# A change to a kernel

A Trainium2 kernel in raw Bass. Each change is traced through the code before it is run; then its result is given, and at the end why.

## The inputs

The reference program's inputs, by name, type and shape:

~~~text
x: float32 [32, 64, 1024]
itok_B_0_23: int32 [32]
itok_B_0_7: int32 [32]
L0_cond_W: float32 [1024, 1024]
L0_cond_b: float32 [1024]
L0_cond_lora_As: float32 [32, 1024, 16]
L0_cond_lora_Bs: float32 [32, 16, 1024]
L0_attn_wq: float32 [1024, 4096]
L0_attn_wk: float32 [1024, 1024]
L0_attn_wv: float32 [1024, 1024]
L0_attn_wo: float32 [4096, 1024]
L0_cond2_W: float32 [1024, 1024]
L0_cond2_Wr: float32 [8, 1024]
L0_cond2_A: float32 [8, 16, 1024]
L0_cond2_B: float32 [8, 1024, 16]
L0_ffn_base_w: float32 [1024, 1024]
L0_ffn_base_b: float32 [1024]
L0_ffn_A: float32 [64, 1024]
L0_ffn_B: float32 [16, 1024, 64]
L0_ffn_router_w: float32 [16, 1024]
~~~

## The kernel

This version passes the check below. Parts that the changes do not touch are left out, as marked.

~~~python
from contextlib import ExitStack
import numpy as np
import concourse.bass as bass
from concourse import mybir
F32 = mybir.dt.float32
F32R = mybir.dt.float32r
I32 = mybir.dt.int32
U32 = mybir.dt.uint32
ALU = mybir.AluOpType
ACT = mybir.ActivationFunctionType
AX = mybir.AxisListType
P = 128
D = 1024
KC = D // P
# ... lines 15 to 19 left out
TT = TOK // NT
# ... lines 21 to 56 left out
T_WO = len(W1_ORDER)
T_AR = T_WO + OKB * KC
# ... lines 59 to 91 left out
def build(nc, x, ids1, ids2, b1, A1, B1, wq, wk, wv, wo, W2, B2, Wf, bf, arf, wr2, tw, consts,
          gates_d, m_d, c2_d, o_d, ws_d, out):
    assert D == TOK and KC == TB
    with ExitStack() as ctx:
# ... lines 96 to 221 left out
        prod = sem("prod")
# ... lines 223 to 225 left out
        cb_sum = sem("cb_sum")
# ... lines 227 to 233 left out
        ws_out = sem("w_sums_out")
# ... lines 235 to 253 left out
        l_hi = sem("lora_hi")
        l_lo = sem("lora_lo")
# ... lines 256 to 260 left out
        c2_lo = sem("c2_lo")
        rexp = sem("route_exp")
        gates_in_sb = sem("gates_tok")
        hg_in = sem("hg_in")
        hf_in = sem("hf_in")
        g_prod = sem("g_prod")
        g_hi = sem("g_hi")
        g_split = sem("g_split")
        held = {e.engine: sem(f"held_{n}") for n, e in (("sp", nc.sync), ("pe", nc.tensor))}
        ident = CT[:, C_ID:C_ID + P]
        iota = CT[:, C_IOTA:C_IOTA + EF]
        block = ctx.enter_context(nc.Block())
        def view(t, n, lo=0, hi=None):
            v = t.rearrange("p (n m) -> p n m", n=n)
            return v[:, :, lo:hi] if hi is not None else v
        def hold(eng):
            eng.sem_inc(held[eng.engine], 1)
        def m_all_out(eng):
            for r in range(4):
                eng.wait_ge(m_out[r], 16 * (KC // 4 + (r == 0)))
        def chunk_of(tensors, k, t=None):
            a = (k % 4) * TOK + (0 if t is None else t * NT)
            return tensors[k // 4][:, a:a + (TOK if t is None else NT)]
        def o_lows(s, tensors=None):
            return (OLP if tensors is None else tensors)[2 * s:2 * s + 2]
        def tile_no(hf, i):
            return hf * T_N + i
        def pool_no(hf, i):
            return hf * T_POOL + i
        def dve_no(hf, i):
            return hf * T_DVE + i - T_POOL
        def raw_count(hf, i):
            loaded = [n for h in range(hf + 1) for n in range(i + 1 if h == hf else T_N)
                      if n != T_AR and n % 2 == i % 2]
            return 16 * len(loaded)
        def pair_no(hf, g, qd):
            return (hf * NKV + g) * QUADS + qd
        def q_done(n, i):
            return n * 7 + i + 1
        def quad_at(n, k):
            return n * 7 + k + 1
        def pair_count(n, h):
            gg, qd = divmod(n, QUADS)
            if h == 0 and gg >= NKV:
                return 16 * (4 * NKV + 3 * (gg - NKV) + 1 + qd)
            return 16 * (4 * gg + 2 + qd)
        def rotated_at(gg, qd, i):
            return 10 * gg + (0, 2, 6)[qd] + i + 1
        def qbase(hf):
            return hf * Q_N
# ... lines 311 to 319 stand in the diff
            return (i + 1) % 2
        def v_cols(t, m):
            return VX[t][:, m * 2 * P:(m + 1) * 2 * P].rearrange("p (s b k) -> p b s k", s=2, b=2)
        def o_lo_at(hf, kb, i):
            return (hf * OKB + kb) * 16 - 4 * (2 * hf + min(kb, 2)) + i + 1
        def o_parts(kb, m):
            if kb + 1 == OKB:
                return range(0)
            if kb == 0:
                return range((0, 4, 7, 10, 13)[m - 11], (4, 7, 10, 13, 16)[m - 11]) if m >= 11 else range(0)
            return range(2 * (m - 8), 2 * (m - 7)) if m >= 8 else range(0)
        def wo_q(kb, j, t):
            if kb == 0 and j < 2:
                return Q_WO + 2 * t + j
            return Q_WO + (kb * KC + j) * TT + t
        def wo_order(kb):
            jt = [(j, t) for j in range(KC) for t in range(TT)]
            return [(0, 0), (1, 0), (0, 1), (1, 1)] + jt[4:] if kb == 0 else jt
        @block.sync
        def _(sp):
            for t in range(TT):
                sp.sem_inc(out_done[t], 16)
            sp.dma_start(CT[:], consts).then_inc(ident_in, 16)
            sp.dma_start(ES[:], arf).then_inc(small_in, 16)
            def load_wf(t, k):
                a = k * D + t * NT
                sp.dma_start(X1[:, a:a + NT], Wf[:, a:a + NT]).then_inc(wf_in[t][k], 16)
            def load_w2(i):
                sp.dma_start(view(RAW[fold_buf(i)][:], KC),
                             W2.rearrange("(k p) n -> p k n", p=P)[:, :, i * P:(i + 1) * P]
                             ).then_inc(fold_in[fold_buf(i)], 16)
            load_w2(0)
            for k in range(KC):
                load_wf(0, k)
            load_w2(1)
            for k in range(KC):
                load_wf(1, k)
            sp.dma_start(view(AR32[:], KC, M_AF, M_AR), view(wr2, KC)).then_inc(const_in, 16)
            sp.dma_start(B1C[:], b1).then_inc(const_in, 16)
            sp.dma_start(BFC[:], bf).then_inc(const_in, 16)
            sp.dma_start(ID1[:], ids1.rearrange("(a b) -> a b", a=1)).then_inc(const_in, 16)
            for s in range(2):
                sp.dma_start(LID[s * SEQ:(s + 1) * SEQ, :],
                             ids2[s:s + 1, :].to_broadcast([SEQ, HALVES * TB])).then_inc(const_in, 16)
            def adapter(hf, n):
                return sp.value_load(ID1[0:1, hf * (BATCH // HALVES) + n:hf * (BATCH // HALVES) + n + 1],
                                     min_val=0, max_val=SLOTS - 1)
            def load_a1(hf, lo=0, hi=TT * SPT):
                for n in range(lo, hi):
                    t, n8 = n // SPT, n % SPT
# ... lines 370 to 376 left out
                                 ).then_inc(x_in[t][k], 16)
            def load_tile(hf, i, src):
                sp.dma_start(RAW[i % 2][:] if i < T_WO or i >= T_AR else view(RAW[i % 2][:], KC), src
                             ).then_inc(raw_in[i % 2], 16)
            for i in range(2, KC + 3):
                if i == 3:
                    load_x(0, 0)
                if 5 <= i <= KC:
                    sp.wait_ge(const_in, 16 * 6)
                    sp.wait_ge(fold_taken, 4)
                    load_a1(0, 4 * (i - 5), 4 * (i - 5) + 4)
                sp.wait_ge(fold_w, i - 1)
                sp.wait_ge(fold_prod, 3 * (i - 2) + 1)
                if i < KC:
                    load_w2(i)
                elif i == KC:
                    sp.dma_start(RAW[fold_buf(i)][:], B2).then_inc(fold_in[fold_buf(i)], 16)
                else:
                    load_tile(0, i - KC - 1, tw[TW_W + W1_ORDER[i - KC - 1][0]])
            def load_w1(hf, n):
                if n >= 2:
                    sp.wait_ge(w_lo, pool_no(hf, n - 2) + 1)
                elif hf:
                    sp.wait_ge(w_lo_d, dve_no(hf - 1, T_N - 2 + n) + 1)
                load_tile(hf, n, tw[TW_W + W1_ORDER[n][0]])
            def load_b1(hf, t, cols):
                for n8 in range(SPT):
                    m = adapter(hf, t * SPT + n8)
                    sp.dma_start(B1S[n8 * RANK1:(n8 + 1) * RANK1, cols], B1[bass.ds(m * RANK1, RANK1), cols]
                                 ).then_inc(b1_in, 16)
            def load_pair(n, hf, g, qd):
                dst = RAWP[:].rearrange("p (k m) -> p k m", k=KC)
                for h in range(2):
                    ks = slice(4 * h, 4 * h + 4)
                    if g == 0 and qd == 0:
                        sp.wait_ge(w_lo, pool_no(hf, T_WO - 2 + h) + 1)
                    elif h == 0 and hf == 0:
                        sp.wait_ge(s_sum, 4 * (n - 1) + 4)
                    elif h == 0:
                        sp.wait_ge(s_lo, 7 * (n - 1) + 1)
                    else:
                        sp.wait_ge(s_lo, 7 * (n - 1) + 6)
                    wide = 2 if hf == 0 or h == 1 else 1
                    if qd == QD_KV:
                        for s, w in enumerate((wk, wv)[:wide]):
                            sp.dma_start(dst[:, ks, s * P:(s + 1) * P],
                                         w.rearrange("(k p) n -> p k n", p=P)[:, ks, g * P:(g + 1) * P]
                                         ).then_inc(pair_in[h], 16)
                    else:
                        c = (g * GQ + 2 * (qd - 1)) * HD
# ... lines 427 to 433 stand in the diff
            def store_sums(n):
                sp.wait_ge(s_sum, 4 * n + 4)
                for k in range(4):
                    sp.dma_start(ws_d[n, k], WT[k][:]).then_inc(ws_out, 16)
            def load_sums(n, first):
                m = n - NKV * QUADS
                if first:
                    sp.wait_ge(ws_out, 64 * NKV * QUADS)
                for k, count in ((1, 3), (0, 4), (3, 5), (2, 7)):
                    if not first:
                        sp.wait_ge(s_lo, 7 * (n - 1) + count)
                    elif k == 1:
                        sp.wait_ge(cb_lo, C_N + C_AT["t1", 0])
                    elif k == 3:
                        sp.wait_ge(prod, qbase(1) + Q_WO)
                    sp.dma_start(WT[k][:], ws_d[m, k]).then_inc(ws_in[k], 16)
            def load_wo(hf, n):
                if n < 2:
                    sp.wait_ge(s_lo, 7 * (pair_no(hf, NKV - 1, QD_23)) + 7)
                else:
                    sp.wait_ge(w_lo, pool_no(hf, T_WO + n - 2) + 1)
                kb, j = n // KC, n % KC
                load_tile(hf, T_WO + n, wo.rearrange("(k p) n -> p k n", p=P)[:, kb * KC:(kb + 1) * KC,
                                                                              j * P:(j + 1) * P])
            def load_o(hf, kb):
                sp.wait_ge(o_stored, 16 * 4 * (hf * NKV + 2 * kb + 2))
                if kb == 0:
                    sp.wait_ge(qprod, q_done(pair_no(hf, NKV - 1, QD_23), 3))
                elif kb == 1:
                    sp.wait_ge(o_stored, 16 * 4 * (hf + 1) * NKV)
                    sp.wait_ge(qprod, q_done(pair_no(hf, NKV - 1, QD_23), 6))
                else:
                    sp.wait_ge(prod, qbase(hf) + wo_q(kb - 2, KC - 1, TT - 1) + 1)
                for c in range(KC):
                    sp.dma_start(chunk_of(o_lows(kb % 2, OWP), c), o_d[kb * KC + c]).then_inc(o_in[c], 16)
            def load_x1(hf):
                sp.wait_ge(qprod, q_done(pair_no(hf, NKV - 1, QD_23), 6))
                for j in range(KC):
                    sp.dma_start(X1[:, j * TOK:(j + 1) * TOK], x[hf * KC + j]).then_inc(x1_in[j], 16)
            for hf in range(HALVES):
                q_base = qbase(hf)
                sp.wait_ge(fold_prod, 3 * (KC + 1))
                if hf:
                    sp.wait_ge(prod, q_base)
                load_x(hf, 1)
                load_w1(hf, 2)
                for t in range(TT):
                    sp.wait_ge(out_done[t], hf * (16 * KC) + 16)
                load_b1(hf, 0, slice(0, D))
                for n in range(3, T_WO):
# ... lines 484 to 546 left out
        def _(pe):
# ... lines 548 to 552 left out
            def main(q, s, xh, xl, start=True, stop=True, m=P, chunk=lambda k: None):
                for k in range(KC):
                    chunk(k)
                    ws = slice(k * P, k * P + m)
                    mm = three(PJ[q % 4][0:m, :], WH[s][:, ws], WL[s][:, ws], xh(k), xl(k),
                               start and k == 0, stop and k == KC - 1)
                return mm
            def flat(tensor, t):
                return lambda k: tensor[:, k * TOK + t * NT:k * TOK + (t + 1) * NT]
            def parts(tensors, t):
                return lambda k: chunk_of(tensors, k, t)
            def tiled(tensor):
                return lambda k: tensor[:, k * NT:(k + 1) * NT]
            pe.wait_ge(small_in, 16)
            def fold_bank(q):
                if q >= 4:
                    pe.wait_ge(fold_taken, q - 3)
            for i in range(KC + 1):
                fold_bank(3 * i)
                pe.wait_ge(fold_in[fold_buf(i)], 16 * (i // 2 + 1))
                for k in range(KC):
                    mm = pe.matmul(PJ[3 * i % 4][:, 0:M_AF], RAW[fold_buf(i)][:, k * P:(k + 1) * P],
                                   ES[:, k * M_AF:(k + 1) * M_AF], start=(k == 0), stop=(k == KC - 1))
                mm.then_inc(fold_prod, 1)
                pe.wait_ge(fold_w, i + 1)
                hold(pe)
                for t in range(D // NT):
                    fold_bank(3 * i + 1 + t)
                    def chunk(k):
                        if i == 0:
                            pe.wait_ge(fold_split, t * KC + k + 1)
                    main(3 * i + 1 + t, fold_buf(i), flat(XH, t), parts(XLP, t), chunk=chunk).then_inc(fold_prod, 1)
            for hf in range(HALVES):
                q_base = qbase(hf)
                def tile_ready(i):
                    if i < T_POOL:
                        pe.wait_ge(w_lo, pool_no(hf, i) + 1)
                    else:
                        pe.wait_ge(w_lo_d, dve_no(hf, i) + 1)
                    hold(pe)
                def bank_free(q):
                    if q_base + q >= 4:
                        pe.wait_ge(taken, q_base + q + 1)
                def c_main(n, chunk=lambda k: None):
                    j, t = W1_ORDER[n]
                    q = QN[f"c{j}.{t}"]
                    tile_ready(T_W1 + n)
                    bank_free(q)
                    mm = main(q, n % 2, tiled(XTH[t]), tiled(XTL[t]), stop=False, chunk=chunk)
                    if n < 2:
                        mm.then_inc(first_used, 1)
                def c_lora(n):
                    j, t = W1_ORDER[n]
                    pe.wait_ge(l_lo, lora_no(hf, n))
                    hold(pe)
                    three(PJ[QN[f"c{j}.{t}"] % 4][:], B1H[n % 3][:], B1L[:, j * P:(j + 1) * P], HMH[:],
                          HML[:, t * NT:(t + 1) * NT], False, True).then_inc(prod, 1)
                def h_lora(t):
                    q = QN[f"h{t}"]
                    bank_free(q)
                    for k in range(KC):
                        ws = slice(t * D + k * P, t * D + (k + 1) * P)
                        mm = three(PJ[q % 4][:], AH[:, ws], AL[:, ws], tiled(XTH[t])(k), tiled(XTL[t])(k),
                                   k == 0, k == KC - 1)
                    mm.then_inc(prod, 1)
                pe.wait_ge(xt_lo, xt_no(hf, 0, KC - 1))
                pe.wait_ge(fold_taken, 3 * (KC + 1) - 1)
                hold(pe)
                c_main(0)
                pe.wait_ge(fold_taken, 3 * (KC + 1))
                c_main(1)
                pe.wait_ge(a_lo, hf + 1)
                hold(pe)
                h_lora(0)
                c_main(2)
                for n in range(3):
                    c_lora(n)
                for n in range(3, T_WO):
                    if n == 4:
                        pe.wait_ge(xt_lo, xt_no(hf, 1, KC - 1))
                        hold(pe)
                        h_lora(1)
                    c_main(n)
                    c_lora(n)
                def product(n, i, first):
                    name, bank = BLOCKS[i], (7 * n + i) % 4
                    gg, qd = divmod(n, QUADS)
                    pg, pq = divmod(n - 1, QUADS)
                    pe.wait_ge(s_lo, 7 * n + LOS[i])
                    if i < 4 and first:
                        pe.wait_ge(taken, q_base + Q_WO - 4 + i + 1 + 4)
                    elif i == 0:
                        pe.wait_ge(quad_in, quad_at(n - 1, A_U3))
                    elif i in (1, 2) and not first and pq == QD_KV:
                        pe.wait_ge(quad_in, quad_at(n - 1, (A_C22, A_C21)[i - 1]))
                    elif i in (1, 2, 3) and not first:
                        pe.wait_ge(rs_in, rotated_at(pg, pq, 1 if pq == QD_KV else i))
                    elif i == 4:
                        pe.wait_ge(p1_in, n + 1)
                    elif i == 5:
                        pe.wait_ge(rs_in, rotated_at(gg, qd, 0))
                    elif i == 6:
                        pe.wait_ge(quad_in, quad_at(n, A_U2))
                    hold(pe)
                    for k in range(4):
                        if first:
                            pe.wait_ge(cb_lo, hf * C_N + C_AT[name, k])
# ... lines 660 to 752 left out
                tile_ready(T_WO)
                tile_ready(T_WO + 1)
# ... lines 755 to 779 left out
                for kb in range(OKB):
                    s = kb % 2
                    for j in range(2 if kb == 0 else 0, KC):
                        tile_ready(T_WO + kb * KC + j)
# ... lines 784 to 887 left out
        def _(act):
# ... lines 889 to 917 left out
                    x_hi(0, 0, 2 * (i - 4) + 1)
                if i == KC:
                    act.wait_ge(fold_prod, 3 * KC)
                    tile_hi(0, 0)
                act.wait_ge(fold_taken, 3 * (i + 1))
                rows = MT[:, (i % 4) * D:(i % 4 + 1) * D]
                if i < KC:
                    act.dma_start(m_d.rearrange("o p (k n) -> k p o n", k=KC)[i], view(rows, KC)
                                  ).then_inc(m_out[i % 4], 16)
                else:
                    act.dma_start(c2_d, rows).then_inc(m_out[i % 4], 16)
            act.wait_ge(const_in, 16 * 6)
            act.wait_ge(fold_prod, 3 * (KC + 1))
            tile_hi(0, 1)
            for hf in range(HALVES):
                q_base = qbase(hf)
                def is_prod(q):
                    act.wait_ge(prod, q_base + q + 1)
                act.wait_ge(a_in, 16 * TT * SPT * (hf + 1))
                if hf:
                    act.wait_ge(prod, qbase(hf))
                act.copy(AH[:], AWS[hf][:]).then_inc(a_hi, 1)
                if hf == 0:
                    m_all_out(act)
                def c_hi(j):
                    is_prod(QN[f"c{j}.0"])
                    dst = CBH["b11" if j < 4 else "b21"][:, (j % 4) * NT:(j % 4 + 1) * NT]
                    act.activation(dst, PJ[QN[f"c{j}.0"] % 4][:], ACT.Identity, bias=B1C[:, j:j + 1]
                                   ).then_inc(cb_hi, 1)
                for n in range(2):
                    act.wait_ge(first_used, 2 * hf + n + 1)
                    tile_hi(hf, n + 2)
                    for k in range(4 * n, 4 * n + 4):
                        x_hi(hf, 1, k)
                def hm_high(t):
                    act.wait_ge(taken, q_base + QN[f"h{t}"] + 1 + 4)
                    if t:
                        act.wait_ge(prod, q_base + QN["c7.0"] + 1)
                    act.copy(HMH[:], HM[:, t * NT:(t + 1) * NT]).then_inc(l_hi, 1)
                def b1_high(n):
                    j, t = W1_ORDER[n]
                    act.wait_ge(b1_in, 16 * SPT * (3 * hf + 1 + (0 if t == 0 else 1 + (j >= 4))))
                    if n >= 3:
                        pj, pt = W1_ORDER[n - 3]
                        act.wait_ge(prod, q_base + QN[f"c{pj}.{pt}"] + 1)
                    elif hf:
                        act.wait_ge(gates_in_sb, 2 * hf)
                    act.copy(B1H[n % 3][:], B1S[:, j * P:(j + 1) * P]).then_inc(l_hi, 1)
                hm_high(0)
                b1_high(0)
# ... lines 968 to 980 stand in the diff
                    if i < 2:
                        act.wait_ge(pair_in[i], pair_count(n, i))
                    if g0:
                        act.wait_ge(prod, q_base + Q_WO - (1 if i < 2 else 0))
                        if i == 6:
                            act.wait_ge(cb_lo, hf * C_N + C_AT["t2", 3])
                    else:
                        act.wait_ge(qprod, q_done(n - 1, i))
                    src = {0: raw3[:, 0:4, 0:P], 1: raw3[:, 4:8, 0:P], 2: view(WT[1][:], 4), 4: view(WT[0][:], 4),
                           3: view(WT[3][:], 4), 5: raw3[:, 4:8, P:2 * P], 6: view(WT[2][:], 4)}[i]
                    sums = {2: 2, 4: 1, 3: 3 if g0 else 4, 6: 4 if g0 else 3}
                    if i in sums and hf == 0:
                        act.wait_ge(s_sum, 4 * n + sums[i])
                    elif i in sums:
                        k = {2: 1, 4: 0, 3: 3, 6: 2}[i]
                        act.wait_ge(ws_in[k], 16 * (n - NKV * QUADS + 1))
                    act.copy(view(SH[i][:], 4), src).then_inc(s_hi, 1)
                for j in range(4):
# ... lines 999 to 1005 stand in the diff
                    q = QN[f"c{j + 4}.1"]
                    is_prod(q)
                    xs = slice(j * NT, (j + 1) * NT)
                    act.activation(CBH["b22"][:, xs], PJ[q % 4][:], ACT.Identity, bias=B1C[:, j + 4:j + 5]
                                   ).then_inc(cb_hi, 1)
                    if j == 3:
                        s_high(pair_no(hf, 0, 0), 2)
# ... lines 1013 to 1019 stand in the diff
                def p1_copy(n):
                    act.wait_ge(qprod, q_done(n, PR_1))
                    if n:
                        act.wait_ge(quad_in, quad_at(n - 1, A_C12))
                    act.copy(X0[:], QB[(7 * n + PR_1) % 4][:]).then_inc(p1_in, 1)
                def exps(v):
                    act.wait_ge(nmax_in, v + 1)
                    for c in range(8):
                        r = (v % 2) * 8 + c
                        ss = SM[v % 2][:, c * SEQ:(c + 1) * SEQ]
                        ins = act.activation(ss, ss, ACT.Exp, bias=NMX[:, r:r + 1], scale=SM_SCALE,
                                             accum_out=SUM[:, r:r + 1])
                    ins.then_inc(exp_in, 1)
                def p_out(v):
                    gg, p, t = v // 4, v // 2 % 2, v % 2
                    act.wait_ge(p_turned, v + 1)
                    if gg:
                        act.wait_ge(pv_done, 4 * (gg - 1) + 2 * t + 2)
                    act.copy(view(PT[t][:], 2, p * 2 * P, (p + 1) * 2 * P), view(TBK, 2)).then_inc(pt_in, 1)
                def v_out(gg):
                    act.wait_ge(v_turned, gg + 1)
                    if gg:
                        act.wait_ge(pv_done, 4 * gg)
                    act.copy(VV[:], TP[0][:]).then_inc(v_in, 1)
                def o_out(gg, t, hb):
                    w = 4 * gg + 2 * t + hb
                    act.wait_ge(pv_done, w + 1)
                    if w:
                        act.wait_ge(o_stored, 16 * w)
                    for b in range(2):
                        ins = act.copy(view(OS_[:], GQ, b * P, (b + 1) * P), view(OB[b], GQ))
                    ins.then_inc(o_taken, 1)
                    act.wait_ge(o_taken, w + 1)
                    head = (gg % NKV) * GQ
                    c = t * NT + hb * (NT // 2)
                    act.dma_start(o_d.rearrange("h p n -> p h n")[:, head:head + GQ, c:c + NT // 2],
                                  view(OS_[:], GQ)).then_inc(o_stored, 16)
                last = pair_no(hf, NKV - 1, QD_23)
                last_gg = hf * NKV + NKV - 1
                def o_high(kb, i):
                    t, c = i // KC, i % KC
                    act.wait_ge(o_in[c], 16 * (hf * OKB + kb + 1))
                    if kb == 1:
                        act.wait_ge(pv_done, 4 * (last_gg + 1))
                    s = kb % 2
                    act.copy(OH[s][:, c * TOK + t * NT:c * TOK + (t + 1) * NT], chunk_of(o_lows(s, OWP), c, t)
                             ).then_inc(o_hi, 1)
                n0 = pair_no(hf, 0, 0)
                for i in (3, 5, 6):
                    s_high(n0, i)
                for g in range(NKV):
                    gg = hf * NKV + g
                    for qd in range(QUADS):
                        n = pair_no(hf, g, qd)
                        more = not (g == NKV - 1 and qd == QD_23)
                        for i in range(7):
# ... lines 1076 to 1110 left out
                            if not more:
                                if i == 2:
                                    act.wait_ge(qprod, q_done(last, 1))
                                    tile_hi(hf, T_WO)
                                if i == 3:
                                    act.wait_ge(qprod, q_done(last, 3))
                                    tile_hi(hf, T_WO + 1)
# ... lines 1118 to 1122 left out
                for kb in range(OKB):
                    for j in range(KC):
                        n = kb * KC + j
                        for t in range(TT):
# ... lines 1127 to 1147 left out
                            if t == TT - 1 and n + 2 < OKB * KC:
                                tile_hi(hf, T_WO + n + 2, wo_q(kb, j, t))
# ... lines 1150 to 1192 left out
                act.copy(H2H[:], H2[:]).then_inc(c2_hi, 1)
                c2_high(0)
                for s in range(KC):
                    if s < KC - 1:
                        tile_hi(hf, T_B + s + 1, Q_O - 1 if s == 0 else Q_O + TT * (s - 1) + 1)
                    if s < KC - 1:
                        c2_high(s + 1)
                    if s:
                        store(s - 1)
                    if hf + 1 < HALVES and s == KC - 1:
                        tile_hi(hf + 1, 0, Q_O + TT * (KC - 2) + 1 - Q_N)
                    if hf + 1 < HALVES and 3 <= s < 7:
                        x_hi(hf + 1, 0, 2 * (s - 3))
                        x_hi(hf + 1, 0, 2 * (s - 3) + 1)
                if hf + 1 < HALVES:
                    tile_hi(hf + 1, 1, Q_O + TT * (KC - 1) + 1 - Q_N)
                store(KC - 1)
        @block.gpsimd
        def _(pool):
            def tile_lo(hf, i):
                pool.wait_ge(w_hi, tile_no(hf, i) + 1)
                pool.tensor_tensor(WL[i % 2][:], RAW[i % 2][:], WH[i % 2][:].bitcast(F32), ALU.subtract
                                   ).then_inc(w_lo, 1)
            for hf in range(HALVES):
                q_base = qbase(hf)
                tile_lo(hf, 0)
                tile_lo(hf, 1)
                for n in range(2, T_WO):
                    tile_lo(hf, n)
                raw3 = RAWP[:].rearrange("p (k m) -> p k m", k=KC)
                a11, a12 = raw3[:, 0:4, 0:P], raw3[:, 4:8, 0:P]
                a21, a22 = raw3[:, 0:4, P:2 * P], raw3[:, 4:8, P:2 * P]
                s1, s2, s4, s3 = (view(WT[k][:], 4) for k in range(4))
                for n in range(pair_no(hf, 0, 0), pair_no(hf, 0, 0) + NKV * QUADS):
                    first = n == pair_no(hf, 0, 0)
                    def low(i, src, count):
                        pool.wait_ge(s_hi, 7 * n + count)
                        pool.tensor_tensor(view(SL[i][:], 4), src, view(SH[i][:].bitcast(F32), 4), ALU.subtract
                                           ).then_inc(s_lo, 1)
                    if hf:
                        low(0, a11, 1)
                        low(1, a12, 2)
                        low(2, s2, 3)
                        low(4, s1, 4)
                        low(3, s3, 5)
                        low(5, a22, 6)
                        low(6, s4, 7)
                        continue
                    if first:
# ... lines 1242 to 1263 stand in the diff
                        low(3, s3, 5)
                        pool.tensor_tensor(s4, a12, s2, ALU.subtract).then_inc(s_sum, 1)
                        low(5, a22, 6)
                        pool.wait_ge(s_sum, 4 * n + 4)
                        low(6, s4, 7)
                        continue
                    pool.tensor_tensor(s4, a12, s2, ALU.subtract).then_inc(s_sum, 1)
                    low(4, s1, 4)
                    pool.tensor_tensor(s3, a11, a21, ALU.subtract).then_inc(s_sum, 1)
                    pool.wait_ge(s_sum, 4 * n + 4)
                    low(3, s3, 5)
                    low(5, a22, 6)
                    low(6, s4, 7)
                def o_low(kb, i):
                    t, c = i // KC, i % KC
                    s = kb % 2
                    pool.wait_ge(o_hi, (hf * OKB + kb) * 16 + i + 1)
                    pool.tensor_tensor(chunk_of(o_lows(s), c, t), chunk_of(o_lows(s, OWP), c, t),
                                       OH[s][:, c * TOK + t * NT:c * TOK + (t + 1) * NT].bitcast(F32), ALU.subtract
                                       ).then_inc(o_lo, 1)
                tile_lo(hf, T_WO)
                tile_lo(hf, T_WO + 1)
                for i in range(KC + 4):
                    o_low(0, i)
                for kb in range(OKB):
                    for j in range(KC):
                        n = kb * KC + j
                        if n + 2 < OKB * KC:
                            tile_lo(hf, T_WO + n + 2)
                        for i in (*o_parts(kb, 2 * j), *o_parts(kb, 2 * j + 1)):
                            if kb or i < KC + 4:
                                o_low(kb + 1, i)
                pool.wait_ge(w_hi, tile_no(hf, T_AR) + 1)
                pool.tensor_tensor(view(WL[0][:], KC, 0, M_AR), view(AR32[:], KC),
                                   view(WH[0][:].bitcast(F32), KC, 0, M_AR), ALU.subtract).then_inc(w_lo, 1)
                pool.wait_ge(hf_in, hf + 1)
                for c in range(KC):
                    pool.wait_ge(comb_in[c // 2], hf * 64 + 64)
                    pool.tensor_tensor(chunk_of(GP, c), chunk_of(GP, c), HF[:], ALU.mult).then_inc(g_prod, 1)
        @block.vector
        def _(dve):
            dve.sem_inc(taken, 4)
            def wf_lo(t, k):
                dve.wait_ge(fold_hi, 2 + t * (KC + 1) + k)
                a = k * D + t * NT
                dve.tensor_tensor(chunk_of(XLP, k, t), X1[:, a:a + NT], XH[:, a:a + NT].bitcast(F32), ALU.subtract
                                  ).then_inc(fold_split, 1)
            def w2_lo(i):
                dve.wait_ge(fold_hi, (1, KC + 2)[i] if i < 2 else WF_N + 1 + i)
# ... lines 1313 to 1357 left out
                if i >= 5:
                    x_lo(0, 0, 2 * (i - 5))
                    x_lo(0, 0, 2 * (i - 5) + 1)
                for n in range(3):
                    take(i, n)
            for hf in range(HALVES):
                q_base = qbase(hf)
                s_base = hf * STEP_N + 3
                steps[0] = 0
                def is_prod(q):
                    dve.wait_ge(prod, q_base + (q + 1))
                dve.wait_ge(a_hi, hf + 1)
                dve.tensor_tensor(AL[:], AWS[hf][:], AH[:].bitcast(F32), ALU.subtract).then_inc(a_lo, 1)
                def h_mask(t):
                    q = QN[f"h{t}"]
                    dve.wait_ge(out_done[t], hf * (16 * KC) + 16)
                    is_prod(q)
                    dve.tensor_tensor(view(HM[:, t * NT:(t + 1) * NT], SPT), view(PJ[q % 4][:], SPT),
                                      CT[:, C_LORA:C_LORA + SPT].unsqueeze(2).to_broadcast([P, SPT, SEQ]),
                                      ALU.mult).then_inc(taken, 1)
                def c_raw(name, j, dst):
                    q = QN[name]
                    is_prod(q)
                    dve.tensor_scalar(dst, PJ[q % 4][:], B1C[:, j:j + 1], None, ALU.add).then_inc(taken, 1)
                    return q_base + q + 1 + 4
                def cb_low(name, k, src):
                    xs = slice(k * NT, (k + 1) * NT)
                    dve.wait_ge(cb_hi, hf * C_N + C_AT[name, k])
                    dve.tensor_tensor(CBL[name][:, xs], src, CBH[name][:, xs].bitcast(F32), ALU.subtract
                                      ).then_inc(cb_lo, 1)
                def hm_low(t):
                    dve.wait_ge(l_hi, masked_no(hf, t))
                    ts = slice(t * NT, (t + 1) * NT)
                    dve.tensor_tensor(HML[:, ts], HM[:, ts], HMH[:].bitcast(F32), ALU.subtract).then_inc(l_lo, 1)
                def b1_low(n):
                    js = slice(W1_ORDER[n][0] * P, (W1_ORDER[n][0] + 1) * P)
                    dve.wait_ge(l_hi, lora_no(hf, n))
                    dve.tensor_tensor(B1L[:, js], B1S[:, js], B1H[n % 3][:].bitcast(F32), ALU.subtract
                                      ).then_inc(l_lo, 1)
                h_mask(0)
                hm_low(0)
                b1_low(0)
                b1_low(1)
                b1_low(2)
                for k in range(KC):
                    x_lo(hf, 1, k)
                for j in range(KC):
                    if j == 4:
                        h_mask(1)
                    name = "b11" if j < 4 else "b21"
# ... lines 1408 to 1426 stand in the diff
                    cb_low("b22", j, CE[1][:])
                    dve.wait_ge(cb_sum, cs + 1)
                    dve.tensor_tensor(CE[1][:], CE[1][:], CR[j][:], ALU.subtract).then_inc(cb_sum, 1)
                    dve.wait_ge(cb_sum, cs + 3)
                    dve.tensor_tensor(CR[j + 4][:], CR[j + 4][:], CE[1][:], ALU.subtract).then_inc(cb_sum, 1)
                    cb_low("t1", j, CR[j][:])
                    cb_low("t3", j, CE[0][:])
                    cb_low("t2", j, CE[1][:])
                    dve.wait_ge(cb_sum, cs + 4)
                    cb_low("t4", j, CR[j + 4][:])
                hd2 = HD // 2
                cos = CT[:, C_COS:C_COS + SEQ].unsqueeze(1).to_broadcast([P, SPT, SEQ])
                def rotate(src, dst, turn):
                    if turn > 1:
                        dve.wait_ge(rotated, turn - 1)
                    s3 = view(src, SPT)
                    dve.tensor_tensor(view(dst, SPT), s3, cos, ALU.mult)
                    for a, b in ((0, hd2), (hd2, 0)):
                        sin = CT[b:b + hd2, C_SIN:C_SIN + SEQ].unsqueeze(1).to_broadcast([hd2, SPT, SEQ])
                        ins = dve.tensor_tensor(view(RS[a:a + hd2, :], SPT), s3[b:b + hd2], sin, ALU.mult)
                    ins.then_inc(rs_in, 1)
                    dve.wait_ge(rs_in, turn)
                    dve.tensor_tensor(dst, dst, RS[:], ALU.add).then_inc(rotated, 1)
                def head_slot(gg, qd, r, t):
                    if qd == QD_KV:
                        if gg:
                            dve.wait_ge(scores, 4 * (gg - 1) + 3 + t)
                        return K[:, t * NT:(t + 1) * NT]
                    unit = 4 * gg + (0 if qd == QD_23 else -2) + t + 1
                    if unit > 0:
                        dve.wait_ge(scores, unit)
                    return Q[r][t][:]
                def mask(v):
                    dve.wait_ge(scores, v + 1)
                    if v >= 2:
                        dve.wait_ge(p_turned, v - 1)
                    ms = slice((v % 2) * 8, (v % 2 + 1) * 8)
                    m = CT[:, C_MASK:C_MASK + SEQ].unsqueeze(1).to_broadcast([P, 8, SEQ])
                    dve.tensor_tensor(view(SM[v % 2][:], 8), view(SCB, 8), m, ALU.add).then_inc(s_masked, 1)
                    dve.wait_ge(s_masked, v + 1)
                    dve.tensor_reduce(MX[:, ms], view(SM[v % 2][:], 8), AX.X, ALU.max).then_inc(max_in, 1)
                    dve.wait_ge(max_in, v + 1)
                    dve.tensor_scalar(NMX[:, ms], MX[:, ms], -SM_SCALE, None, ALU.mult).then_inc(nmax_in, 1)
                def normalise(v):
                    ms = slice((v % 2) * 8, (v % 2 + 1) * 8)
                    dve.wait_ge(exp_in, v + 1)
                    dve.reciprocal(RCP[:, ms], SUM[:, ms]).then_inc(rcp_in, 1)
                    dve.wait_ge(rcp_in, v + 1)
                    dve.tensor_tensor(view(SM[v % 2][:], 8), view(SM[v % 2][:], 8),
                                      RCP[:, ms].unsqueeze(2).to_broadcast([P, 8, SEQ]), ALU.mult
# ... lines 1477 to 1770 left out
~~~

## The check

Each version is built for the chip and then run in the instruction-level simulator with its race detector on. The run must end, and the outputs must be finite and agree with the reference within bounds. A version can fail by a data race, a semaphore race, a deadlock, NaN or inf, wrong values, a read of memory that it has not written, or a refusal by the build. The simulator fills memory that was never written with NaN and refuses most reads of bytes that still belong to an earlier tile.

## Change 1, to the kernel above

~~~diff
--- before.py
+++ after.py
@@ -311,9 +311,9 @@
         def xt_no(hf, t, k):
             return (hf * TT + t) * KC + k + 1
         def lora_no(hf, n):
-            return hf * (T_WO + TT) + n + 2 + (n >= KC)
+            return hf * (T_WO + TT) + n + 2 + (n > KC)
         def masked_no(hf, t):
-            return hf * (T_WO + TT) + 1 + t * (KC + 1)
+            return hf * (T_WO + TT) + 1 + t * (KC + 2)
         def c2_no(hf, s):
             return hf * (KC + 1) + s + 2
         def fold_buf(i):
@@ -427,7 +427,7 @@
                         sp.dma_start(dst[:, ks, 0:wide * P],
                                      wq.rearrange("(k p) n -> p k n", p=P)[:, ks, c:c + wide * HD]
                                      ).then_inc(pair_in[h], 16)
-                    if h == 0 and n and hf == 0:
+                    if h == (1 if n == 1 else 0) and n and hf == 0:
                         store_sums(n - 1)
                 if hf:
                     load_sums(n, g == 0 and qd == 0)
@@ -968,13 +968,13 @@
                 b1_high(1)
                 b1_high(2)
                 for n in range(KC):
+                    if n == KC - 1:
+                        hm_high(1)
                     c_hi(n)
                     if n >= 2:
                         tile_hi(hf, n + 2, QN[f"c{n}.0"])
-                    if n + 3 < KC:
+                    if n + 3 <= KC:
                         b1_high(n + 3)
-                hm_high(1)
-                b1_high(KC)
                 raw3 = RAWP[:].rearrange("p (k m) -> p k m", k=KC)
                 def s_high(n, i):
                     g0 = n == pair_no(hf, 0, 0)
@@ -999,7 +999,10 @@
                     n = KC + 2 * j
                     if n + 2 < T_WO:
                         tile_hi(hf, n + 2, QN[f"c{j}.1"])
-                    b1_high(n + 1)
+                    if j == 0:
+                        b1_high(n + 1)
+                    if n + 2 < T_WO:
+                        b1_high(n + 2)
                     if j == 3:
                         s_high(pair_no(hf, 0, 0), 0)
                         s_high(pair_no(hf, 0, 0), 1)
@@ -1013,7 +1016,7 @@
                         s_high(pair_no(hf, 0, 0), 4)
                     if n + 3 < T_WO:
                         tile_hi(hf, n + 3, QN[f"c{j + 4}.1"])
-                        b1_high(n + 2)
+                        b1_high(n + 3)
                     for i, (name, src) in enumerate((("t1", CR[j]), ("t3", CE[0]), ("t2", CE[1]), ("t4", CR[j + 4]))):
                         act.wait_ge(cb_sum, hf * 16 + 4 * j + i + 1)
                         act.copy(CBH[name][:, xs], src[:]).then_inc(cb_hi, 1)
@@ -1242,22 +1245,24 @@
                         pool.wait_ge(cb_lo, hf * C_N + C_AT["t1", 0])
                     else:
                         pool.wait_ge(s_lo, 7 * n)
-                        pool.wait_ge(ws_out, 64 * n)
+                    early = first or n == 1
                     for h in range(2):
                         pool.wait_ge(pair_in[h], pair_count(n, h))
-                    if first:
-                        low(0, a11, 1)
-                        low(1, a12, 2)
+                        if early:
+                            low(h, (a11, a12)[h], h + 1)
+                    if not first:
+                        pool.wait_ge(ws_out, 64 * n)
                     pool.tensor_tensor(s1, a21, a22, ALU.add).then_inc(s_sum, 1)
                     pool.wait_ge(s_sum, 4 * n + 1)
                     pool.tensor_tensor(s2, s1, a11, ALU.subtract).then_inc(s_sum, 1)
-                    if not first:
+                    if not early:
                         low(0, a11, 1)
                         low(1, a12, 2)
                     pool.wait_ge(s_sum, 4 * n + 2)
                     low(2, s2, 3)
                     if first:
                         pool.wait_ge(prod, q_base + Q_WO)
+                        pool.wait_ge(cb_sum, hf * 16 + 16)
                         pool.tensor_tensor(s3, a11, a21, ALU.subtract).then_inc(s_sum, 1)
                         low(4, s1, 4)
                         pool.wait_ge(s_sum, 4 * n + 3)
@@ -1408,19 +1413,22 @@
                     dve.wait_ge(cb_hi, hf * C_N + C_AT[name, j % 4])
                     dve.wait_ge(taken, c_raw(f"c{j}.0", j, CR[j][:]))
                     cb_low(name, j % 4, CR[j][:])
-                    if j + 3 < KC:
+                    if j + 3 <= KC:
                         b1_low(j + 3)
-                hm_low(1)
-                b1_low(KC)
+                    if j == KC - 2:
+                        hm_low(1)
                 for j in range(4):
                     if j:
                         dve.wait_ge(cb_lo, hf * C_N + C_AT["t2", j - 1])
                     c_raw(f"c{j}.1", j, CE[0][:])
-                    b1_low(KC + 2 * j + 1)
+                    if j == 0:
+                        b1_low(KC + 1)
+                    if j < 3:
+                        b1_low(KC + 2 * j + 2)
                     dve.wait_ge(cb_hi, hf * C_N + C_AT["b22", j])
                     dve.wait_ge(taken, c_raw(f"c{j + 4}.1", j + 4, CE[1][:]))
                     if j < 3:
-                        b1_low(KC + 2 * j + 2)
+                        b1_low(KC + 2 * j + 3)
                     cs = hf * 16 + 4 * j
                     dve.tensor_tensor(CR[j][:], CE[0][:], CR[j][:], ALU.subtract).then_inc(cb_sum, 1)
                     dve.tensor_tensor(CE[0][:], CE[1][:], CE[0][:], ALU.subtract).then_inc(cb_sum, 1)
~~~

### Trace

1. The diff in order.
 - `lora_no`: the extra one starts at n > KC instead of n >= KC. `masked_no(hf, 1)` moves from +10 to +11. Both are thresholds on `l_hi`, and `lora_no` on `l_lo` too.
 - SP `load_pair`: for n == 1, `store_sums(0)` moves behind the h = 1 load (`ws_out`, WT, `ws_d`).
 - ACT `for n in range(KC)`: `hm_high(1)` goes to the top of trip 7, and `b1_high(8)` to trip 5 (HMH, B1H, `l_hi`).
 - ACT j loop: B1H tiles 9 to 15 are made one tile earlier.
 - Pool: for n = 1, lows 0 and 1 come before the `ws_out` wait. For the first pair, `cb_sum` >= 16 is waited for before s3 is written.
 - DVE: `b1_low(8)` goes to j = 5, `hm_low(1)` to the end of j = 6, and the later `b1_low` calls one tile earlier (HML, B1L, `l_lo`).

2. Constants. D == TOK = 1024 and KC = 8. From the slices `t * D + k * P` and `k * D + t * NT`, with `range(D // NT)` beside TT = TOK // NT, NT is 512 (the half-TOK chunk; `c0.0`/`c0.1` name two t values), so TT = 2. The c tiles number KC * TT = 16 = T_WO. A half therefore makes 18 increments on `l_hi` and on `l_lo`.

3. ACT order on `l_hi`, half 0. `hm_high(0)` is 1, and b1_high 0, 1, 2 are 2, 3, 4. Trips n = 0 to 5 give b1_high 3 to 8, counts 5 to 10. Trip 6 gives none (9 <= 8 is false). Trip 7 gives `hm_high(1)`, count 11. At j = 0, n = 8: b1_high(9) is 12, b1_high(10) is 13, and b1_high(11) is 14. At j = 1, tiles 12 and 13; at j = 2, tiles 14 and 15, counts 17 and 18. At j = 3, n = 14, no call is made. The total is 18.

4. DVE order on `l_lo`. hm_low(0) is 1, b1_low 0 to 2 are 2 to 4, j = 0 to 5 give b1_low 3 to 8 as 5 to 10, and j = 6 gives hm_low(1) as 11. Then j = 0 gives 9, 10, 11; j = 1 gives 12, 13; j = 2 gives 14, 15. `masked_no(0, 1)` = 1 + 10 = 11 and `lora_no(0, 9)` = 9 + 2 + 1 = 12, while `lora_no(0, 8)` = 10. As count positions these all match both producers.

5. Does each threshold also cover what its consumer reads? PE `c_lora(n)` has one data wait, `pe.wait_ge(l_lo, lora_no(hf, n))`, and then reads `B1H[n % 3][:]`, `B1L[:, j * P:...]`, `HMH[:]` and `HML[:, t * NT:(t + 1) * NT]`. Which t has tile 8? ACT pairs `n = KC + 2 * j` with `tile_hi(hf, n + 2, QN[f"c{j}.1"])`, and DVE uses `b1_low(KC + 2 * j + 2)` beside `c{j}.1`, so W1_ORDER[8] is (0, 1). Tile 8 is the first with t = 1, and needs HMH and HML of t = 1.
 Before the change, `lora_no(0, 8)` was 11 and hm_low(1) was the 10th increment, so the wait covered it. Now the wait is for 10, while hm_low(1) is the 11th. The count 10 is met by `b1_low(8)` at DVE j = 5.

6. Could another wait of PE order those accesses?
 - `tile_ready(8)` waits for pool's low of tile 8, which follows `tile_hi(hf, 8, ...)`. ACT issues that in trip n = 6, ahead of `hm_high(1)` in trip 7, so it gives no order.
 - `bank_free(QN["c0.1"])`: `prod` order is h0, c0 to c3, h1, c4 to c7, c0.1, making c0.1 number 10. The wait is `taken` >= 11, which with the initial 4 means seven takes, up to c4.0. hm_low(1) follows the take of c6.0. No order here either.
 - `hold(pe)` only increments `held`. `three` receives operands and is printed without a wait argument; its body is left out.
 - In the other direction, `hm_high(1)` waits for `prod` of c7.0, which protects the old HMH from being overwritten under c_lora(7). Nothing makes c_lora(8) follow the new write.
 So ACT's write of HMH, and DVE's write of `HML[:, 512:1024]`, are unordered with PE's reads in c_lora(8). The Trainium skill, on the architecture, says engines run in parallel and synchronise only through semaphores.

7. How would it show? PE spends c_main(8), 8 chunks of `three`, between c_lora(7) and c_lora(8), so the copy may well land in time and the values be right. HML is written by hm_low(1) after HMH, also probably in time. The missing edge exists on every schedule, so a race detector finds it even with correct numbers. A read of old bytes in HML is possible only if PE wins.

8. Is a deadlock met before it? `hm_high(1)` needs `prod` of c7.0. c_lora(7) needs `l_lo` 9, given at DVE j = 4, and tile 7, made on ACT in trip 5. The bank of c7.0 needs `taken` 10, up to h1, which DVE takes at j = 4. DVE at j = 6 waits for `l_hi` 11 without holding anything ACT or PE then needs. The printed lines close no cycle. b1_high(8) in trip 5 needs the t = 1 load of B1S; SP's place for it is left out, so it cannot be settled here.

9. B1H slots: b1_high(8) waits for `prod` of tile 5, b1_high(11) for tile 8, and b1_high(15) for tile 12, each through `W1_ORDER[n - 3]`. B1L columns 0 to 127 are rewritten by b1_low(8) after `l_hi` 10, whose producer had waited for c5.0, well past c_lora(0). Clean.

10. Sums of pair 1. SP loads h = 1 after `s_lo` >= 6, then stores WT after `s_sum` >= 4. Pool does low(0) after `pair_in[0]` and `s_hi` 8, low(1) after `pair_in[1]` and `s_hi` 9, and still waits for `ws_out` 64 before s1 overwrites WT. ACT's s_high(1, 0) and s_high(1, 1) do not wait on `s_sum`. No WT overwrite is exposed.

11. `cb_sum` >= 16 before s3: DVE makes four increments per j, 16 in all. The b22 copy that j = 3 needs is issued by ACT before its s_high calls for items 2 and 4, and of `s_sum` those need only 2 and 1, both ahead of this wait on Pool. It closes.

12. Weighing: the shifted counts agree with their producers, but c_lora(8) now waits for b1_low(8) alone and not for the t = 1 mask halves in HMH and HML. The missing order is certain in half 0; the unseen SP load is only a lesser risk of deadlock. The forecast is a data race on HMH or HML between ACT or DVE and PE.

Verdict before the run: it fails with a data race (chance of passing: 4 in 100).

### Result

The version failed with a data race.

~~~text
RaceCondition: Single-core race (core 0)
READ(h_masked_hi_161) without proper synchronization with prior op WRITE(h_masked_hi_161) which is Activation instruction #78, but this READ is only synchronized with Activation instructions through #77.
Prior Instruction I-17577 : ACT TensorCopy wait:S[prod]>=10 out=[dt.float32r@h_masked_hi_161_set:[[512, 128], [1, 512]]] in=[dt.float32@h_masked_82_set+512:[[1024, 128], [1, 512]]]  update:S[lora_hi]++1
Current Instruction I-3506 :  PE Matmult out=[dt.float32@prod2_set:[[512, 128], [1, 512]]] in=[dt.float32r@h_masked_hi_161_set:[[512, 128], [1, 512]], dt.float32r@b1_hi2_177_set:[[128, 128], [1, 128]]] start_tensor_calc=False stop_tensor_calc=False tile_size=(128, 128) tile_position=(0, 0) 
~~~

## Trying a fix

Step 5 found it: ACT #78 is `hm_high(1)`, waiting for `prod` >= 10, and PE's read of `h_masked_hi_161` is `c_lora(8)`, synchronised only through ACT #77. The wait must cover `masked_no(hf, t)` too; raising `lora_no` itself would also raise `b1_low(8)`'s `l_hi` wait.

~~~diff
--- before.py
+++ after.py
@@ -604,5 +604,5 @@
                 def c_lora(n):
                     j, t = W1_ORDER[n]
-                    pe.wait_ge(l_lo, lora_no(hf, n))
+                    pe.wait_ge(l_lo, max(lora_no(hf, n), masked_no(hf, t)))
                     hold(pe)
                     three(PJ[QN[f"c{j}.{t}"] % 4][:], B1H[n % 3][:], B1L[:, j * P:(j + 1) * P], HMH[:],
~~~

For tile 8 the maximum is 11 in half 0 and 29 in half 1, the increment of `hm_low(1)`, which itself follows the HMH copy. Every other tile keeps its count. `hm_high(1)` needs only `prod` of c7.0, issued before `c_lora(8)`, so the longer wait closes no cycle. What remains is the risk of a second fault in the left-out SP loads of B1S or around the moved sums; that risk looks small. Chance of passing: 85 in 100.

The patched version passed the check.

The patched version passed in the simulator and was not run on a chip. The pass confirms that `l_lo` >= 11 closes the reported race and that the longer wait deadlocks nothing. One sentence of the try is too narrow: `hm_high(1)` does not need only `prod` of c7.0. It also waits for `taken` >= 10 in half 0, the take of h1. `bank_free` of c7.0 waits for the same count before that product, so this wait closes no cycle either. This cures the fault and keeps every reordering of the change. Of the `c_lora` calls, only `c_lora(8)` of each half gives up starting before `hm_low(1)`. A separate wait for `masked_no(hf, 1)` ahead of `c_lora(8)` in PE's loop would serve too.

## Why change 1 failed

The deciding rule is in the code: where no other wait orders an operand of `c_lora` after its write, the wait on `l_lo` must reach a count that does. Before the change `hm_low(1)` was the 10th increment and the wait for tile 8 was for 11, so one count covered both. A chip could be harmed too: the Trainium skill's architecture page calls unsynced concurrent access to the same memory a real hazard. No version was run on a chip, so wrong values there were not observed.

The trace in hindsight. The forecast was right, and by the right cause. Steps 4 to 6 decided it. One detail of step 1 is false: B1H tile 9 keeps its place (`b1_high(n + 1)` at j = 0, `l_hi` count 12 before and after), and among the calls of the ACT j loop only tiles 10 to 15 move one tile earlier. The same holds for `b1_low(9)` on DVE, at count 12 of `l_lo`. The forecast does not rest on it, and steps 3 and 4 count the calls correctly.

Step 2 inferred NT = 512 and step 5 inferred W1_ORDER[8] = (0, 1), whose definitions are left out. The message supports NT with the +512 read and its 512 columns, and tile 8 with prod2 and b1_hi2, which are bank 10 % 4 and slot 8 % 3. Step 8 left SP's t = 1 load of B1S open; the patched version keeps that order and passed, so it does not deadlock there. The `HML` race of step 6 is the same missing edge, and the patched version does not have it. Steps 10 and 11 also stand in the patched version.

To carry over. When producers that share one counting semaphore are reordered, recount each consumer's wait against every operand that no other wait orders, not only the one the count is named after; here the first tile with t = 1 needed the mask halves as well as its B1 tile.
